# A change to a kernel

A Trainium2 kernel in Tile for eight cores. Each change is traced through the code before it is run; then its result is given, and at the end why.

## The inputs

From the reference program:

~~~python
kernel_name = 'mk_conv_preact_d2_conv_nchw192_b24503'
~~~

The reference program's inputs, by name, type and shape, before any split over the cores:

~~~text
x: bfloat16 [8, 192, 64, 64]
L0_conv_w1: bfloat16 [24, 192]
L0_conv_b1: bfloat16 [24]
L0_conv_a1: bfloat16 [1]
L0_conv_w2: bfloat16 [24, 192]
L0_conv_b2: bfloat16 [24]
L0_conv_a2: bfloat16 [1]
L0_conv_wa: bfloat16 [192, 192]
L0_conv_ba: bfloat16 [192]
L0_conv_aa: bfloat16 [1]
L1_conv_m0: bfloat16 [192, 3, 1]
L1_conv_m1: bfloat16 [192, 3, 3]
L1_conv_m2: bfloat16 [192, 3, 3]
L1_conv_m3: bfloat16 [192, 1, 3]
L1_conv_b0: bfloat16 [192, 3, 1]
L1_conv_b1: bfloat16 [192, 3, 1]
L1_conv_b2: bfloat16 [192, 3, 1]
L1_conv_b3: bfloat16 [192, 1, 1]
L1_conv_f0: bfloat16 [192, 3, 1]
L1_conv_f1: bfloat16 [192, 3, 1]
L1_conv_f2: bfloat16 [192, 3, 1]
~~~

## The kernel

This version passes the check below. Parts that the changes do not touch are left out, as marked.

~~~python
from contextlib import ExitStack
import ml_dtypes
import numpy as np
import concourse.bass as bass
from concourse import mybir
BF = mybir.dt.bfloat16
F = mybir.dt.float32
I32 = mybir.dt.int32
AF = mybir.ActivationFunctionType
ALU = mybir.AluOpType
# ... lines 11 to 19 stand in the diff
def _chan(t, r):
    c = r % 42
    if t < 4:
        return 42 * t + c
    if t < 8:
        return 168 + 6 * (t - 4) + c % 6
    return 168 + c if c < 24 else None
SEL = []
for _t in range(NSET):
    for _h in range(2):
        if any(_chan(_t, r) is not None and _chan(_t, r) // 96 == _h for r in range(42)):
            SEL.append((_t, _h))
def _consts():
    p96 = np.arange(96)
    g96 = (p96[:, None] // 6 == p96[None, :] // 6).astype(np.float32) / (6.0 * 4096)
    r = np.arange(126)
    mask = (r[:, None] % 42 == np.arange(42)[None, :]).astype(np.float32)
    big = np.zeros((128, 128 + 96 + 128 + 42 + 4), np.float32)
    big[:, 0:128] = np.eye(128, dtype=np.float32)
    big[:96, 128:224] = g96
    q = np.arange(128)
    krow = (q % 64 >= 32) & (q % 64 < 56)
    big[:, 224:352] = (krow[:, None] & krow[None, :] & (q[:, None] % 64 == q[None, :] % 64)) / 4096.0
    big[:126, 352:394] = mask
    for i in range(4):
        big[:, 394 + i] = (q // 32 == i) & (q % 32 < 24)
    sel = np.zeros((96, len(SEL), 126), np.float32)
    for n, (t, h) in enumerate(SEL):
        for rr in range(126):
# ... lines 49 to 55 stand in the diff
    out = outs[0]
    v, s, g, te, sy = nc.vector, nc.scalar, nc.gpsimd, nc.tensor, nc.sync
    big, sel = _consts()
    cdram = nc.inline_tensor(big, name="ktable")
# ... lines 60 to 66 stand in the diff
        C = cp.tile([128, big.shape[1]], F, name="C")
        SL = cp.tile([96, len(SEL), 126], F, name="SL")
        identb = cp.tile([128, 128], BF, name="identb")
        selb = cp.tile([128, 4], BF, name="selb")
        XR = cp.tile([126, 4, 4096], BF, name="XR")
        XS = cp.tile([126, 5, 512], BF, name="XS")
        x2pack = cp.tile([126, NPACK, 512], BF, name="x2pack")
        RW = cp.tile([126, NSET, 16], F, name="RW")
        WX = cp.tile([128, 2, NSET, 126], BF, name="WX")
# ... lines 76 to 82 stand in the diff
        ident = C[:, 0:128]
        g96 = C[:96, 128:224]
        kmean = C[:, 224:352]
        mask42 = C[:126, 352:394]
        with ExitStack() as att:
            ap = att.enter_context(tc.sbuf_pool(name="att", bufs=1))
            X = ap.tile([97, 2, 4096], BF, name="X")
            Q = ap.tile([128, 4096], BF, name="Q")
            K = ap.tile([128, 4096], BF, name="K")
            V = ap.tile([128, 32, 193], BF, name="V")
            xh = x.rearrange("(h p) n -> p h n", p=96)
# ... lines 94 to 100 left out
            for k in range(4):
                eng = sy if k % 2 == 0 else s
                eng.dma_start(out=X[0:96, :, k * 1024 : (k + 1) * 1024], in_=xh[:, :, k * 1024 : (k + 1) * 1024])
            sy.dma_start(out=wan[:], in_=ins["L0_conv_wa"].rearrange("(h p) c -> p h c", p=96))
            sy.dma_start(out=C[:], in_=cdram[:, :])
            sy.dma_start(out=w1n[0:24, :], in_=ins["L0_conv_w1"][:, :])
            sy.dma_start(out=w1n[32:56, :], in_=ins["L0_conv_w2"][:, :])
            sy.dma_start(out=X[96:97, :, :].rearrange("p a b -> p (a b)"), in_=odram[:, :])
            sy.dma_start(out=bar[96:97, 0:24], in_=ins["L0_conv_b1"][:].unsqueeze(0))
            sy.dma_start(out=bar[96:97, 32:56], in_=ins["L0_conv_b2"][:].unsqueeze(0))
            sy.dma_start(out=bar[96:97, 64:256], in_=ins["L0_conv_ba"][:].unsqueeze(0))
            for i in range(4):
                a = ins["L0_conv_" + ("a1", "a2")[i % 2]]
                g.dma_start(out=al[32 * i : 32 * i + 32, 0:1], in_=a[:].unsqueeze(0).to_broadcast([32, 1]))
            g.dma_start(out=al[:, 1:2], in_=ins["L0_conv_aa"][:].unsqueeze(0).to_broadcast([128, 1]))
            R = ap.tile([96, 2, 43], BF, name="R")
            col = 0
            with nc.allow_non_contiguous_dma(reason="small parameter rows"):
                for nm, wd in (("m0", 3), ("m1", 9), ("m2", 9), ("m3", 3), ("f0", 3), ("f1", 3), ("f2", 3), ("b0", 3), ("b1", 3), ("b2", 3), ("b3", 1)):
                    g.dma_start(out=R[:, :, col : col + wd], in_=ins["L1_conv_" + nm].rearrange("(h p) a b -> p h (a b)", p=96))
                    col += wd
            g.dma_start(out=SL[:].rearrange("p a b -> p (a b)"), in_=sdram[:, :])
            st1 = ap.tile([96, 2, 6, 6], F, name="st1")
# ... lines 124 to 149 stand in the diff
                    te.transpose(pt[:, 0:64], w1n[:, 96 * h : 96 * h + 96], identb[:64, :64])
# ... lines 151 to 188 stand in the diff
                        for h in range(2):
                            for c in range(2):
                                o0 = 2048 * c + 1024 * i + 512 * b
                                te.matmul(pq[64 * c : 64 * c + 64, b, :], W[:, h, 0:64], X[:, h, o0 : o0 + 512], start=h == 0, stop=h == 1, skip_group_check=True)
                    src = pq[:].rearrange("p a b -> p (a b)")
# ... lines 194 to 202 stand in the diff
                for hf in range(2):
# ... lines 204 to 247 stand in the diff
                with ExitStack() as sl:
                    lp = sl.enter_context(tc.sbuf_pool(name="slow", bufs=1))
                    lq = sl.enter_context(tc.psum_pool(name="slowp", bufs=1))
                    Qs = lp.tile([128, 4096], BF, name="Qs")
                    mcol = lp.tile([128, 32], F, name="mcol")
                    hb = lp.tile([128, 2, 32], BF, name="hb")
                    hr = lp.tile([32, 2, 128], BF, name="hr")
                    v.tensor_scalar(out=Qs[:], in0=Q[:], scalar1=C[:, 394:395], scalar2=None, op0=ALU.mult)
                    with tc.For_i(0, 32) as i:
                        m2 = lp.tile([128, 2], F, name="m2")
                        for hf in range(2):
                            ps = lq.tile([128, 4, 512], F, name="ps", tag=f"ps{hf}")
                            for b in range(4):
                                te.matmul(ps[:, b, :], Qs[:, bass.ds(i * 128, 128)], K[:, 2048 * hf + 512 * b : 2048 * hf + 512 * b + 512], start=True, stop=True)
                            v.tensor_reduce(out=m2[:, hf : hf + 1], in_=ps[:], axis=AX.XY, op=ALU.max)
                        v.tensor_reduce(out=mcol[:, bass.ds(i, 1)], in_=m2[:], axis=AX.X, op=ALU.max, negate=True)
                    v.tensor_copy(out=hb[:, 0, :], in_=mcol[:])
                    v.tensor_tensor(out=hb[:, 1, :], in0=mcol[:], in1=hb[:, 0, :], op=ALU.subtract)
                    for n in range(2):
                        pt = lq.tile([32, 128], BF, name="pt", tag="ps0")
                        te.transpose(pt[:], hb[:, n, :], identb[:])
                        v.tensor_copy(out=hr[:, n, :], in_=pt[:])
                    for a in range(4):
                        for n in range(2):
                            sy.dma_start(out=Q[32 * a + 24 + n : 32 * a + 25 + n, :].rearrange("p (a b) -> p a b", a=32), in_=hr[:, n, :])
            with ExitStack() as loop:
# ... lines 274 to 276 left out
                mb = loop.enter_context(tc.sbuf_pool(name="mb", bufs=2))
# ... lines 278 to 280 left out
                ON = {}
                def qk(b):
                    nb, m0 = b // 8, (b % 8) * 4
                    St = [sp_.tile([128, 2, 512], F, name="S", tag="S") for _ in range(2)]
                    for i in range(4):
                        te.matmul(
                            St[i // 2][:, i % 2, :],
                            K[32 * i : 32 * i + 32, 128 * (m0 + i) : 128 * (m0 + i) + 128],
                            Q[32 * i : 32 * i + 32, 512 * nb : 512 * nb + 512],
                            start=True, stop=True,
                        )
                    for i in range(2):
                        P = pbuf.tile([128, 2, 512], BF, name="P", tag="P")
                        s.activation(P[:], St[i][:], AF.Exp)
                        Pt[b, i] = P
                def pvm(b):
                    nb, m0 = b // 8, (b % 8) * 4
                    if m0 == 0:
                        acc[nb] = [accp.tile([128, 512], F, name=f"acc{i}", tag=f"acc{i}") for i in range(2)]
                        ON[nb] = mb.tile([128, 4, 192], BF, name="on")
                    for pr in range(2):
                        for i in range(4):
                            m = m0 + i
                            for n in range(2):
                                te.matmul(
                                    acc[nb][pr][:, 193 * n : 193 * n + 193],
                                    Pt[b, i // 2][:, i % 2, 256 * pr + 128 * n : 256 * pr + 128 * n + 128],
                                    V[:, m, :],
                                    start=(m == 0 and n == 0), stop=m == 31, skip_group_check=True,
                                )
                        if b % 8 == 7:
                            rec = mb.tile([128, 2], F, name="rec", tag=f"rec{pr}")
# ... lines 313 to 319 stand in the diff
                    for n in range(n0, n1):
# ... lines 321 to 332 stand in the diff
                    for j in range(3):
                        sy.dma_start(out=XR[42 * j : 42 * j + 42, :, cols], in_=x2d[0:168, cols].rearrange("(t p) n -> p t n", p=42))
                        if nb < 7:
                            r0 = 42 * j + 6 * nb
                            sy.dma_start(out=XS[r0 : r0 + 6, 0:4, :], in_=x2d[168:192, cols].rearrange("(t p) n -> p t n", p=6))
                        else:
                            sy.dma_start(out=XS[42 * j : 42 * j + 24, 4, :], in_=x2d[168:192, cols])
                TB = ap.tile([96, 2, 3, 16], F, name="TB")
                BT = ap.tile([96, 2, 10], F, name="BT")
                BH = ap.tile([96, 2, 20], BF, name="BH")
                g.memset(WX[:], 0.0)
                g.memset(W2[:], 0.0)
# ... lines 345 to 353 stand in the diff
                    r3 = ap.tile([96, 2, 3], F, name="r3")
                    r1 = ap.tile([96, 2, 1], F, name="r1")
                    s0 = sp[:, :, 0:3]
                    b0, b1, b2, b3 = bb[:, :, 0:3], bb[:, :, 3:6], bb[:, :, 6:9], bb[:, :, 9:10]
                    def tt(o_, a, b, op):
                        v.tensor_tensor(out=o_, in0=a, in1=b, op=op)
                    bc = lambda a: a.unsqueeze(1).to_broadcast([96, 3, 3])
                    bj = lambda a: a.unsqueeze(2).to_broadcast([96, 3, 3])
                    for h in range(2):
                        M1 = sp[:, h, 3:12].rearrange("p (i j) -> p i j", i=3)
                        M1t = sp[:, h, 3:12].rearrange("p (i j) -> p j i", i=3)
                        M2 = sp[:, h, 12:21].rearrange("p (i j) -> p i j", i=3)
                        M2t = sp[:, h, 12:21].rearrange("p (i j) -> p j i", i=3)
                        M3 = sp[:, h, 21:24]
                        t_, u_ = TB[:, h], tmp[:, h]
                        tt(t_[:, :, 0:3], M1t, bj(s0[:, h]), ALU.mult)
                        tt(t_[:, :, 3:6], M1t, bj(tf[:, h, 0:3]), ALU.mult)
                        v.tensor_copy(out=t_[:, :, 6:9], in_=M2t)
                        v.tensor_reduce(out=r3[:, h], in_=t_[:, :, 0:3].rearrange("p j i -> p i j"), axis=AX.X, op=ALU.add)
                        v.tensor_scalar(out=BT[:, h, 0:3], in0=r3[:, h], scalar1=-0.5, scalar2=None, op0=ALU.mult)
                        v.tensor_scalar(out=BT[:, h, 3:6], in0=r3[:, h], scalar1=0.5, scalar2=None, op0=ALU.mult)
                        tt(u_, M1, bc(b0[:, h]), ALU.mult)
                        v.tensor_reduce(out=r3[:, h], in_=u_, axis=AX.X, op=ALU.add)
                        tt(t_[:, :, 14], r3[:, h], b1[:, h], ALU.add)
                        tt(u_, M2, bc(t_[:, :, 14]), ALU.mult)
# ... lines 379 to 401 left out
                def biases():
                    T = sp_.tile([20, 2, 1024], BF, name="TB2", tag="S")
# ... lines 404 to 409 left out
                    with nc.allow_non_contiguous_dma(reason="small bias rows"):
                        for k in range(10):
                            if k < 6:
                                dst, c0 = WX[126:128, k // 3], 42 * (k % 3)
                            elif k < 9:
                                dst, c0 = W2[126:128], 42 * (k - 6)
                            else:
                                dst, c0 = W3[126:128, 0], 84
# ... lines 418 to 424 left out
                def weights():
                    mk = mask42.unsqueeze(1).to_broadcast([126, NSET, 42])
                    col = lambda c: RW[:, :, c : c + 1].to_broadcast([126, NSET, 42])
                    for i in range(3):
                        c0 = 42 * i
                        for sd in range(2):
                            g.tensor_tensor(out=WX[0:126, sd, :, c0 : c0 + 42], in0=mk, in1=col(i), op=ALU.mult)
                        g.tensor_tensor(out=W1[:, :, c0 : c0 + 42], in0=mk, in1=col(3 + i), op=ALU.mult)
                        g.tensor_tensor(out=W2[0:126, :, c0 : c0 + 42], in0=mk, in1=col(6 + i), op=ALU.mult)
                    for i in range(2):
                        g.tensor_tensor(out=W3[0:126, i, :, 84:126], in0=mk, in1=col(9 + i), op=ALU.mult)
                with tc.manual_schedule(engines={ENG.PE, ENG.Activation}):
                    LAG = 1
                    for b in range(nbatch + LAG):
# ... lines 439 to 442 left out
                            pvm(d)
                            if d >= 8 and d % 8 == 1:
                                tr(d // 8 - 1)
                                spread(d // 8 - 1)
                        if b == 4:
                            params()
                        if b == 14:
# ... lines 450 to 495 stand in the diff
                    sy.dma_start(out=x2pack[42 * a : 42 * a + 42, p, :], in_=x2d[42 * t : 42 * t + 42, 512 * k : 512 * k + 512])
                elif t < 8:
                    c0 = 168 + 6 * (t - 4)
                    for kk in range(7):
                        r0 = 42 * a + 6 * kk
# ... lines 501 to 511 stand in the diff
                xs = XR[:, t, 512 * k : 512 * k + 512] if t < 4 else XS[:, t - 4, :]
                z = wk.tile([126, 2, 512], F, name="z", tag="z")
                for i in range(2):
                    e = v if u == 0 and i == 1 else g
                    e.tensor_scalar(out=z[:, i, :], in0=xs, scalar1=sz[:, t : t + 1], scalar2=bz[:, i, t : t + 1], op0=ALU.mult, op1=ALU.add)
                v.tensor_scalar(out=xhs[u % 3][0:126, :], in0=xs, scalar1=rs2[:, t : t + 1], scalar2=nm2[:, t : t + 1], op0=ALU.mult, op1=ALU.add)
                ZZ[u] = z
            def f1(u):
                t = UNITS[u][0]
                T0[u] = wk.tile([126, 2, 512], BF, name="T0", tag="T0")
                s.activation(T0[u][:], ZZ[u][:], AF.Tanh)
                P1[u] = p1.tile([126, 2, 512], F, name="P1", tag="P1")
                for i in range(2):
# ... lines 525 to 549 stand in the diff
                return 24 if p == NPACK - 1 else 126
            def f4a(p):
                n = rows(p)
                ps = P3[p]
                lo = wf.tile([126, 512], F, name="lo", tag="lo")
                su = wf.tile([126, 2, 512], F, name="su", tag="su")
                v.tensor_copy(out=lo[:n], in_=ps[:n, 0, :])
                v.scalar_tensor_tensor(out=su[:n, 0, :], in0=ps[:n, 1, :], scalar=-1.0, in1=lo[:n], op0=ALU.mult, op1=ALU.min)
                v.scalar_tensor_tensor(out=su[:n, 1, :], in0=lo[:n], scalar=-1.0, in1=ps[:n, 1, :], op0=ALU.mult, op1=ALU.min)
                FF[p] = su
            def f4s(p):
                n = rows(p)
                sg = wf.tile([126, 2, 512], F, name="sg", tag="sg")
                d = wf.tile([126, 512], F, name="d", tag="d")
                s.activation(sg[:n], FF[p][:n], AF.Sigmoid)
                e = v if p == NPACK - 1 else g
                e.tensor_tensor(out=d[:n], in0=sg[:n, 1, :], in1=sg[:n, 0, :], op=ALU.subtract)
                FF[p] = d
            def f4b(p):
                n = rows(p)
                d = FF[p]
# ... lines 571 to 579 stand in the diff
                        continue
# ... lines 581 to 613 stand in the diff
~~~

## The check

Each version is built for the chip and then run in the instruction-level simulator with its race detector on. The run must end, and the outputs must be finite and agree with the reference within bounds. A version can fail by a data race, a semaphore race, a deadlock, NaN or inf, wrong values, a read of memory that it has not written, or a refusal by the build. The simulator fills memory that was never written with NaN and refuses most reads of bytes that still belong to an earlier tile. Tile gives a tile its slot at its first write; tiles of one tag take their slots in the order in which the code first writes them, while other ready work may be reordered; a deadlock over slots is found when the kernel is built. The race detector takes semaphore waits and drains, with what follows from them, as order. Queue order serves between TensorE's matmuls and transposes, except in the row-tile case below; on another engine it does not order a compute instruction's write after an earlier compute instruction's read, whatever the distance. It also counts as data races, when nothing orders them, two engines on one PSUM bank and 32-partition quadrant, reads included; two matmuls from different row tiles of one tiling mode into one bank and quadrant; and two Pool instructions in which different Q7 cores both read or both write the same 16 partitions, the cores being counted from each operand's start partition. A wait on an engine's compute instruction covers its earlier compute instructions. Most reads of SBUF or PSUM bytes last written under another tensor's name are refused, padding included.

## Change 1, to the kernel above

~~~diff
--- before.py
+++ after.py
@@ -11,9 +11,10 @@
 AX = mybir.AxisListType
 ENG = mybir.EngineType
 NSET = 9
-UNITS = [(t, k) for t in range(4) for k in range(8)] + [(4 + i, 0) for i in range(4)] + [(8, 7)]
+UNITS = [(0, k) for k in range(8)] + [(4 + i, 0) for i in range(4)] + [(t, k) for t in range(1, 4) for k in range(8)] + [(8, 7)]
 NU = len(UNITS)
 NPACK = (NU + 2) // 3
+NDR = 6
 SAFE = 3600.0
 def input_shard_spec():
     return {"x": (("core_a", "core_b", "hbm"), None, None, None)}
@@ -49,7 +50,7 @@
             ch = _chan(t, rr)
             if ch is not None and ch // 96 == h:
                 gbase = (ch % 96) // 6 * 6
-                sel[gbase : gbase + 6, n, rr] = 1.0 / 6.0
+                sel[gbase : gbase + 6, n, rr] = 1.0 / (6.0 * 4096)
     return big, sel.reshape(96, -1)
 def kernel(tc, ins, outs):
     nc = tc.nc
@@ -60,7 +61,7 @@
     sdram = nc.inline_tensor(sel, name="kselect")
     odram = nc.inline_tensor(np.ones((1, 8192), dtype=ml_dtypes.bfloat16), name="kones")
     x = ins["x"].rearrange("b c h w -> (b c) (h w)")
-    outv = out.rearrange("b c h w -> b c (h w)")
+    outc = out.rearrange("b c h w -> c b (h w)")
     with ExitStack() as top:
         cp = top.enter_context(tc.sbuf_pool(name="const", bufs=1))
         dp = top.enter_context(tc.tile_pool(name="dram", bufs=1, space=bass.MemoryType.DRAM))
@@ -76,7 +77,20 @@
         W1 = cp.tile([126, NSET, 126], BF, name="W1")
         W2 = cp.tile([128, NSET, 126], BF, name="W2")
         W3 = cp.tile([128, 2, NSET, 210], BF, name="W3")
-        st2 = cp.tile([96, 2, 9, 6], F, name="st2")
+        st2 = cp.tile([96, 2, 7, 6], F, name="st2")
+        sa2 = cp.tile([96, 2, 2, 2], F, name="sa2")
+        wk = top.enter_context(tc.sbuf_pool(name="l1w", bufs=2))
+        xhs = [cp.tile([128, 512], BF, name=f"xh{i}") for i in range(3)]
+        u1s = [cp.tile([128, 2, 512], BF, name=f"u1{i}") for i in range(4)]
+        mv2 = cp.tile([96, 2, 2], F, name="mv2")
+        me2 = cp.tile([96, 2, 2], F, name="me2")
+        gm2 = cp.tile([126, NSET, 2], F, name="gm2")
+        va2 = cp.tile([126, NSET], F, name="va2")
+        rs2 = cp.tile([126, NSET], F, name="rs2")
+        nm2 = cp.tile([126, NSET], F, name="nm2")
+        sz = cp.tile([126, NSET], F, name="sz")
+        bz = cp.tile([126, 2, NSET], F, name="bz")
+        s.preload_act_table_set("natural_log_exp_and_others")
         x2d = dp.tile([192, 4096], BF, name="x2d")
         mhalf = cp.tile([128, NSET], F, name="mhalf")
         g.memset(mhalf[:], -0.5)
@@ -124,26 +138,52 @@
             mv1 = ap.tile([96, 2, 2], F, name="mv1")
             me1 = ap.tile([96, 2, 2], F, name="me1")
             sa1 = ap.tile([96, 2, 2], F, name="sa1")
-            jk = ap.tile([96, 1024], BF, name="jk")
-            for h in range(2):
-                s.activation(jk[:], X[0:96, h, 1024:2048], AF.Identity, accum_out=sa1[:, h, 0:1])
-                s.activation(jk[:], X[0:96, h, 1024:2048], AF.Square, accum_out=sa1[:, h, 1:2])
-            for n, k in enumerate((0, 1, 4, 5, 6, 7)):
-                for h in range(2):
-                    v.bn_stats(out=st1[:, h, n, :], in_=X[0:96, h, 512 * k : 512 * k + 512])
-            for h in range(2):
-                v.bn_aggr(out=mv1[:, h, :], in_=st1[:, h, :, :])
-            v.tensor_tensor(out=me1[:, :, 1], in0=mv1[:, :, 0], in1=mv1[:, :, 0], op=ALU.mult)
-            v.tensor_tensor(out=me1[:, :, 1], in0=me1[:, :, 1], in1=mv1[:, :, 1], op=ALU.add)
-            v.tensor_copy(out=me1[:, :, 0], in_=mv1[:, :, 0])
-            v.scalar_tensor_tensor(out=me1[:], in0=me1[:], scalar=3072.0, in1=sa1[:], op0=ALU.mult, op1=ALU.add)
+            alf = ap.tile([128, 2], F, name="alf")
+            gm = ap.tile([96, 2, 2], F, name="gm")
+            var1 = ap.tile([96, 2], F, name="var1")
+            rs1 = ap.tile([96, 2], F, name="rs1")
+            nmp = ap.tile([96, 2, 2, 97], BF, name="nmp")
+            nm1 = ap.tile([96, 2], F, name="nm1")
+            g.memset(nmp[:], 0.0)
+            sp = ap.tile([96, 2, 24], F, name="sp")
+            e1 = ap.tile([96, 2, 24], F, name="e1")
+            tf = ap.tile([96, 2, 9], F, name="tf")
+            bb = ap.tile([96, 2, 10], F, name="bb")
+            flag = ap.tile([1, 1], I32, name="flag")
+            g.memset(V[:, :, 192:193], 1.0)
             with ExitStack() as pro:
                 pp = pro.enter_context(tc.psum_pool(name="pro", bufs=2))
                 pb = pro.enter_context(tc.psum_pool(name="prob", bufs=3))
+                pw = pro.enter_context(tc.sbuf_pool(name="prow", bufs=1))
+                rl = pro.enter_context(tc.sbuf_pool(name="rl", bufs=3))
+                W = pw.tile([97, 2, 256], BF, name="W")
+                brow = pw.tile([97, 256], F, name="brow")
+                jk = pw.tile([96, 1024], BF, name="jk")
+                Y32 = pw.tile([128, 2048], F, name="Y32")
+                Yb = pw.tile([128, 2048], BF, name="Yb")
+                SQ = pw.tile([128, 2048], BF, name="SQ")
+                ks = pw.tile([128, 2], F, name="ks")
+                km = pw.tile([128, 1], F, name="km")
+                nmx = pw.tile([128, 2], F, name="nmx")
+                mx2 = pw.tile([1, 2], F, name="mx2")
+                pro.enter_context(tc.manual_schedule(engines={ENG.PE, ENG.Activation, ENG.DVE}))
+                for h in range(2):
+                    s.activation(jk[:], X[0:96, h, 1024:2048], AF.Identity, accum_out=sa1[:, h, 0:1])
+                    s.activation(jk[:], X[0:96, h, 1024:2048], AF.Square, accum_out=sa1[:, h, 1:2])
+                for n, k in enumerate((0, 1, 4, 5, 6, 7)):
+                    for h in range(2):
+                        v.bn_stats(out=st1[:, h, n, :], in_=X[0:96, h, 512 * k : 512 * k + 512])
+                for h in range(2):
+                    v.bn_aggr(out=mv1[:, h, :], in_=st1[:, h, :, :])
                 v.tensor_copy(out=identb[:], in_=ident)
+                v.tensor_tensor(out=me1[:, :, 1], in0=mv1[:, :, 0], in1=mv1[:, :, 0], op=ALU.mult)
+                v.tensor_copy(out=me1[:, :, 0], in_=mv1[:, :, 0])
+                v.tensor_tensor(out=me1[:, :, 1], in0=me1[:, :, 1], in1=mv1[:, :, 1], op=ALU.add)
                 v.tensor_copy(out=selb[:], in_=C[:, 394:398])
-                alf = ap.tile([128, 2], F, name="alf")
+                v.scalar_tensor_tensor(out=me1[:], in0=me1[:], scalar=3072.0, in1=sa1[:], op0=ALU.mult, op1=ALU.add)
                 v.tensor_scalar(out=alf[:], in0=al[:], scalar1=-1.0, scalar2=1.0, op0=ALU.mult, op1=ALU.add)
+                gs = pp.tile([96, 4], F, name="gs", tag="small")
+                te.matmul(gs[:], g96, me1[:].rearrange("p a b -> p (a b)"), start=True, stop=True)
                 pts = []
                 for h in range(2):
                     pt = pb.tile([96, 256], BF, name="pt", tag="big")
@@ -151,38 +191,23 @@
                     for n in range(2):
                         te.transpose(pt[:, 64 + 96 * n : 160 + 96 * n], wan[:, n, 96 * h : 96 * h + 96], identb[:96, :96])
                     pts.append(pt)
-                gs = pp.tile([96, 4], F, name="gs", tag="small")
-                te.matmul(gs[:], g96, me1[:].rearrange("p a b -> p (a b)"), start=True, stop=True)
-                gm = ap.tile([96, 2, 2], F, name="gm")
                 v.tensor_copy(out=gm[:].rearrange("p a b -> p (a b)"), in_=gs[:])
-                var1 = ap.tile([96, 2], F, name="var1")
-                rs1 = ap.tile([96, 2], F, name="rs1")
                 v.tensor_tensor(out=var1[:], in0=gm[:, :, 0], in1=gm[:, :, 0], op=ALU.mult)
+                v.tensor_scalar(out=nm1[:], in0=gm[:, :, 0], scalar1=-1.0, scalar2=None, op0=ALU.mult)
                 v.tensor_tensor(out=var1[:], in0=gm[:, :, 1], in1=var1[:], op=ALU.subtract)
+                v.tensor_copy(out=nmp[:, :, 0, 96], in_=nm1[:])
                 v.tensor_scalar(out=var1[:], in0=var1[:], scalar1=0.0, scalar2=1e-5, op0=ALU.max, op1=ALU.add)
                 g.tensor_tensor(out=rs1[:], in0=var1[:], in1=mhalf[:96, 0:2], op=ALU.pow)
-                nmp = ap.tile([96, 2, 2, 97], BF, name="nmp")
-                nm1 = ap.tile([96, 2], F, name="nm1")
-                g.memset(nmp[:], 0.0)
-                v.tensor_scalar(out=nm1[:], in0=gm[:, :, 0], scalar1=-1.0, scalar2=None, op0=ALU.mult)
-                v.tensor_copy(out=nmp[:, :, 0, 96], in_=nm1[:])
                 v.tensor_tensor(out=nmp[:, :, 1, 96], in0=nm1[:], in1=nmp[:, :, 0, 96], op=ALU.subtract)
-                W = ap.tile([97, 2, 256], BF, name="W")
                 for h in range(2):
                     v.tensor_scalar(out=W[0:96, h, :], in0=pts[h][:], scalar1=rs1[:, h : h + 1], scalar2=None, op0=ALU.mult)
                 pbv = pp.tile([97, 256], F, name="pbv", tag="small")
                 for i in range(4):
                     h, l = i // 2, i % 2
                     te.matmul(pbv[:], nmp[:, h, l, :], W[0:96, h, :], start=i == 0, stop=i == 3)
-                brow = ap.tile([97, 256], F, name="brow")
                 v.tensor_tensor(out=brow[96:97, :], in0=pbv[96:97, :], in1=bar[96:97, :], op=ALU.add)
                 v.tensor_copy(out=W[96:97, 0, :], in_=brow[96:97, :])
                 v.tensor_tensor(out=W[96:97, 1, :], in0=brow[96:97, :], in1=W[96:97, 0, :], op=ALU.subtract)
-                Y32 = ap.tile([128, 2048], F, name="Y32")
-                Yb = ap.tile([128, 2048], BF, name="Yb")
-                SQ = ap.tile([128, 2048], BF, name="SQ")
-                ks = ap.tile([128, 2], F, name="ks")
-                rl = pro.enter_context(tc.sbuf_pool(name="rl", bufs=4))
                 for i in range(2):
                     pq = pb.tile([128, 2, 512], F, name="pq", tag="big")
                     for b in range(2):
@@ -194,9 +219,33 @@
                     r = rl.tile([128, 1024], F, name="r", tag="r")
                     s.activation(r[:], src, AF.Relu, scale=-1.0)
                     v.scalar_tensor_tensor(out=Y32[:, 1024 * i : 1024 * i + 1024], in0=r[:], scalar=alf[:, 0:1], in1=src, op0=ALU.mult, op1=ALU.add, accum_out=ks[:, i : i + 1])
+                pvt = {}
+                def vmm(i):
+                    pvt[i] = pb.tile([128, 2, 512], F, name="pv", tag="big")
+                    for b in range(4):
+                        m = 4 * i + b
+                        dst = pvt[i][:, b // 2, 192 * (b % 2) : 192 * (b % 2) + 192]
+                        for h in range(2):
+                            te.matmul(dst, X[:, h, 128 * m : 128 * m + 128], W[:, h, 64:256], start=(h == 0 and b % 2 == 0), stop=h == 1, skip_group_check=True)
+                def vout(i):
+                    src = pvt[i][:, :, 0:384]
+                    r = rl.tile([128, 1024], F, name="r", tag="r")
+                    rv = r[:, 0:768].rearrange("p (a c) -> p a c", a=2)
+                    dst = V[:, 4 * i : 4 * i + 4, 0:192].rearrange("p (a b) c -> p a b c", a=2)
+                    if i in (3, 6):
+                        q = rl.tile([128, 1024], F, name="q", tag="q", bufs=1)
+                        s.activation(rv, src, AF.Identity)
+                        g.tensor_scalar(out=q[:, 0:768], in0=r[:, 0:768], scalar1=0.0, scalar2=alf[:, 1:2], op0=ALU.min, op1=ALU.mult)
+                        g.tensor_tensor(out=dst, in0=r[:, 0:768].rearrange("p (a b c) -> p a b c", a=2, b=2), in1=q[:, 0:768].rearrange("p (a b c) -> p a b c", a=2, b=2), op=ALU.subtract)
+                        return
+                    s.activation(rv, src, AF.Relu, scale=-1.0)
+                    v.scalar_tensor_tensor(
+                        out=dst, in0=rv.rearrange("p a (b c) -> p a b c", b=2), scalar=alf[:, 1:2],
+                        in1=src.rearrange("p a (b c) -> p a b c", b=2), op0=ALU.mult, op1=ALU.add,
+                    )
+                vmm(0)
                 pk = pp.tile([128, 2], F, name="pk", tag="small")
                 te.matmul(pk[:], kmean, ks[:], start=True, stop=True)
-                km = ap.tile([128, 1], F, name="km")
                 v.tensor_reduce(out=km[:], in_=pk[:], axis=AX.X, op=ALU.add)
                 for i in range(2):
                     v.tensor_scalar(out=Yb[:, 1024 * i : 1024 * i + 1024], in0=Y32[:, 1024 * i : 1024 * i + 1024], scalar1=km[:], scalar2=None, op0=ALU.subtract)
@@ -204,44 +253,31 @@
                     for a in range(4):
                         for D, b, eng in ((K, 32, sy), (Q, 0, g)):
                             eng.dma_start(out=D[32 * a : 32 * a + 32, 2048 * hf : 2048 * hf + 2048], in_=Yb[b + 64 * hf : b + 64 * hf + 32, :])
+                vmm(1)
+                vmm(2)
+                vout(0)
                 s.activation(SQ[:], Yb[:], AF.Square)
-                for i in range(8):
-                    pv = pb.tile([128, 2, 512], F, name="pv", tag="big")
-                    for b in range(4):
-                        m = 4 * i + b
-                        dst = pv[:, b // 2, 192 * (b % 2) : 192 * (b % 2) + 192]
-                        for h in range(2):
-                            te.matmul(dst, X[:, h, 128 * m : 128 * m + 128], W[:, h, 64:256], start=(h == 0 and b % 2 == 0), stop=h == 1, skip_group_check=True)
-                    src = pv[:, :, 0:384]
-                    r = rl.tile([128, 1024], F, name="r", tag="r")
-                    rv = r[:, 0:768].rearrange("p (a c) -> p a c", a=2)
-                    s.activation(rv, src, AF.Relu, scale=-1.0)
-                    v.scalar_tensor_tensor(
-                        out=V[:, 4 * i : 4 * i + 4, 0:192].rearrange("p (a b) c -> p a b c", a=2),
-                        in0=rv.rearrange("p a (b c) -> p a b c", b=2), scalar=alf[:, 1:2],
-                        in1=src.rearrange("p a (b c) -> p a b c", b=2), op0=ALU.mult, op1=ALU.add,
-                    )
-                g.memset(V[:, :, 192:193], 1.0)
+                vout(1)
+                vmm(3)
                 pn = pp.tile([128, 16, 4], F, name="pn", tag="small")
                 for i in range(16):
                     te.matmul(pn[:, i, :], SQ[:, 128 * i : 128 * i + 128], selb[:], start=True, stop=True, skip_group_check=True)
-                nmx = ap.tile([128, 2], F, name="nmx")
                 v.tensor_reduce(out=nmx[:], in_=pn[:].rearrange("p i (h q) -> p q i h", h=2), axis=AX.XY, op=ALU.max)
                 pf = pp.tile([1, 2, 128], F, name="pf", tag="small")
                 for n in range(2):
                     te.transpose(pf[:, n, :], nmx[:, n : n + 1], ident)
-                mx2 = ap.tile([1, 2], F, name="mx2")
-                flag = ap.tile([1, 1], I32, name="flag")
+                vout(2)
                 v.tensor_reduce(out=mx2[:], in_=pf[:], axis=AX.X, op=ALU.max)
                 v.tensor_tensor(out=mx2[:, 0:1], in0=mx2[:, 0:1], in1=mx2[:, 1:2], op=ALU.mult)
                 v.tensor_scalar(out=flag[:], in0=mx2[:, 0:1], scalar1=SAFE, scalar2=None, op0=ALU.is_gt)
-                sp = ap.tile([96, 2, 24], F, name="sp")
-                e1 = ap.tile([96, 2, 24], F, name="e1")
-                tf = ap.tile([96, 2, 9], F, name="tf")
-                bb = ap.tile([96, 2, 10], F, name="bb")
+                for i in range(4, 8):
+                    vmm(i)
+                    vout(i - 1)
+                vout(7)
                 v.scalar_tensor_tensor(out=e1[:], in0=R[:, :, 0:24], scalar=-1.0, in1=R[:, :, 0:24], op0=ALU.mult, op1=ALU.min)
+                v.tensor_scalar(out=tf[:], in0=R[:, :, 24:33], scalar1=40.0, scalar2=-40.0, op0=ALU.min, op1=ALU.max)
                 s.activation(e1[:], e1[:], AF.Exp)
-                s.activation(tf[:], R[:, :, 24:33], AF.Tanh)
+                s.activation(tf[:], tf[:], AF.Exp, scale=2.0)
                 s.activation(e1[:], e1[:], AF.Ln, bias=1.0)
             unsafe = nc.values_load(flag[0:1, 0:1], min_val=0, max_val=1)
             with tc.If(unsafe > 0):
@@ -313,7 +349,10 @@
                             a2 = acc[nb][pr][:, 0:386].rearrange("p (a b) -> p a b", a=2)
                             v.reciprocal(out=rec[:], in_=a2[:, :, 192])
                             for n in range(2):
-                                v.tensor_scalar(out=ON[nb][:, 2 * pr + n, :], in0=a2[:, n, 0:192], scalar1=rec[:, n : n + 1], scalar2=None, op0=ALU.mult)
+                                if nb == 7 and n == 1:
+                                    s.activation(ON[nb][:, 2 * pr + n, :], a2[:, n, 0:192], AF.Identity, scale=rec[:, n : n + 1])
+                                else:
+                                    v.tensor_scalar(out=ON[nb][:, 2 * pr + n, :], in0=a2[:, n, 0:192], scalar1=rec[:, n : n + 1], scalar2=None, op0=ALU.mult)
                 def tr(nb, prs=(0, 1)):
                     T = sp_.tile([128, 2, 512], F, name="T", tag="S")
                     n0, n1 = 2 * prs[0], 2 * prs[-1] + 2
@@ -321,12 +360,17 @@
                         for h in range(2):
                             te.matmul(T[0:96, h, 128 * n : 128 * n + 128], ON[nb][:, n, 96 * h : 96 * h + 96], identb[:], start=n == n0, stop=n == n1 - 1, skip_group_check=True)
                     c0, c1 = 128 * n0, 128 * n1
+                    sls = [X[0:96, h, 512 * nb + c0 : 512 * nb + c1] for h in range(2)]
+                    if nb < 7:
+                        for h in range(2):
+                            v.tensor_tensor(out=sls[h], in0=T[0:96, h, c0:c1], in1=sls[h], op=ALU.add)
+                        for h in range(2):
+                            v.bn_stats(out=st2[:, h, nb, :], in_=sls[h])
+                        return
                     for h in range(2):
-                        sl_ = X[0:96, h, 512 * nb + c0 : 512 * nb + c1]
-                        v.tensor_tensor(out=sl_, in0=T[0:96, h, c0:c1], in1=sl_, op=ALU.add)
-                    for h in range(2):
-                        sl_ = X[0:96, h, 512 * nb + c0 : 512 * nb + c1]
-                        v.bn_stats(out=st2[:, h, nb + (prs == (1,)), :], in_=sl_)
+                        v.scalar_tensor_tensor(out=sls[h], in0=T[0:96, h, c0:c1], scalar=1.0, in1=sls[h], op0=ALU.mult, op1=ALU.add, accum_out=sa2[:, h, prs[0], 0:1])
+                        jk2 = mb.tile([96, 256], BF, name="jk2")
+                        s.activation(jk2[:], sls[h], AF.Square, accum_out=sa2[:, h, prs[0], 1:2])
                 def spread(nb):
                     cols = slice(512 * nb, 512 * nb + 512)
                     sy.dma_start(out=x2d[:, cols].rearrange("(h p) n -> p h n", p=96), in_=X[0:96, :, cols])
@@ -345,9 +389,14 @@
                 g.memset(W3[:], 0.0)
                 g.memset(RW[:], 0.0)
                 g.memset(XS[:, 4, :], 0.0)
+                for t_ in xhs + u1s:
+                    g.memset(t_[96:128], 1.0)
                 tab = dp.tile([192, 3, 16], F, name="tab")
                 btab = dp.tile([20, 192], BF, name="btab")
                 def params():
+                    v.tensor_scalar(out=tf[:], in0=tf[:], scalar1=1.0, scalar2=None, op0=ALU.add)
+                    v.reciprocal(out=tf[:], in_=tf[:])
+                    v.tensor_scalar(out=tf[:], in0=tf[:], scalar1=-2.0, scalar2=1.0, op0=ALU.mult, op1=ALU.add)
                     v.scalar_tensor_tensor(out=sp[:], in0=R[:, :, 0:24], scalar=0.0, in1=e1[:], op0=ALU.max, op1=ALU.add)
                     v.tensor_copy(out=bb[:], in_=R[:, :, 33:43])
                     tmp = ap.tile([96, 2, 3, 3], F, name="tmp")
@@ -450,46 +499,41 @@
                             biases()
                         if b == 18:
                             weights()
+                    for h in range(2):
+                        v.bn_aggr(out=mv2[:, h, :], in_=st2[:, h, :, :])
+                    v.tensor_tensor(out=me2[:, :, 1], in0=mv2[:, :, 0], in1=mv2[:, :, 0], op=ALU.mult)
+                    v.tensor_copy(out=me2[:, :, 0], in_=mv2[:, :, 0])
+                    v.tensor_tensor(out=me2[:, :, 1], in0=me2[:, :, 1], in1=mv2[:, :, 1], op=ALU.add)
                     tr(7, (0,))
+                    v.scalar_tensor_tensor(out=me2[:], in0=me2[:], scalar=3584.0, in1=sa2[:, :, 0, :], op0=ALU.mult, op1=ALU.add)
                     tr(7, (1,))
+                    v.tensor_tensor(out=me2[:], in0=me2[:], in1=sa2[:, :, 1, :], op=ALU.add)
+                    s.preload_act_table_set("sigmoid_and_others")
                     spread(7)
         with ExitStack() as l1:
-            lp = l1.enter_context(tc.sbuf_pool(name="l1c", bufs=1))
-            wk = l1.enter_context(tc.sbuf_pool(name="l1w", bufs=2))
             wf = l1.enter_context(tc.sbuf_pool(name="l1f", bufs=2))
-            xhs = [lp.tile([128, 512], BF, name=f"xh{i}") for i in range(3)]
-            u1s = [lp.tile([128, 2, 512], BF, name=f"u1{i}") for i in range(3)]
-            for t_ in xhs + u1s:
-                g.memset(t_[96:128], 1.0)
-            mv2 = lp.tile([96, 2, 2], F, name="mv2")
-            me2 = lp.tile([96, 2, 2], F, name="me2")
-            gm2 = lp.tile([126, NSET, 2], F, name="gm2")
-            va2 = lp.tile([126, NSET], F, name="va2")
-            rs2 = lp.tile([126, NSET], F, name="rs2")
-            nm2 = lp.tile([126, NSET], F, name="nm2")
-            sz = lp.tile([126, NSET], F, name="sz")
-            bz = lp.tile([126, 2, NSET], F, name="bz")
-            for h in range(2):
-                v.bn_aggr(out=mv2[:, h, :], in_=st2[:, h, :, :])
-            v.tensor_tensor(out=me2[:, :, 1], in0=mv2[:, :, 0], in1=mv2[:, :, 0], op=ALU.mult)
-            v.tensor_tensor(out=me2[:, :, 1], in0=me2[:, :, 1], in1=mv2[:, :, 1], op=ALU.add)
-            v.tensor_copy(out=me2[:, :, 0], in_=mv2[:, :, 0])
-            with tc.psum_pool(name="gp2", bufs=1) as gp2:
-                gs2 = gp2.tile([126, NSET, 2], F, name="gs2")
+            p1 = l1.enter_context(tc.psum_pool(name="p1", bufs=2))
+            p2 = l1.enter_context(tc.psum_pool(name="p2", bufs=1))
+            p3 = l1.enter_context(tc.psum_pool(name="p3", bufs=1))
+            def gn2mm(lo, hi, pool, tag):
+                gs2 = pool.tile([126, NSET, 2], F, name="gs2", tag=tag)
                 for n, (t, h) in enumerate(SEL):
-                    same = [i for i, (t_, _) in enumerate(SEL) if t_ == t]
-                    te.matmul(gs2[:, t, :], SL[:, n, :], me2[:, h, :], start=n == same[0], stop=n == same[-1], skip_group_check=True)
-                for a, b in ((0, 1), (1, NSET)):
-                    v.tensor_copy(out=gm2[:, a:b], in_=gs2[:, a:b])
-                    v.tensor_tensor(out=va2[:, a:b], in0=gm2[:, a:b, 0], in1=gm2[:, a:b, 0], op=ALU.mult)
-                    v.tensor_tensor(out=va2[:, a:b], in0=gm2[:, a:b, 1], in1=va2[:, a:b], op=ALU.subtract)
-                    v.tensor_scalar(out=va2[:, a:b], in0=va2[:, a:b], scalar1=0.0, scalar2=1e-5, op0=ALU.max, op1=ALU.add)
-                    g.tensor_tensor(out=rs2[:, a:b], in0=va2[:, a:b], in1=mhalf[:126, a:b], op=ALU.pow)
-                    v.scalar_tensor_tensor(out=nm2[:, a:b], in0=gm2[:, a:b, 0], scalar=-1.0, in1=rs2[:, a:b], op0=ALU.mult, op1=ALU.mult)
-                    v.tensor_tensor(out=sz[:, a:b], in0=RW[:, a:b, 11], in1=rs2[:, a:b], op=ALU.mult)
-                    for i in range(2):
-                        v.tensor_tensor(out=bz[:, i, a:b], in0=RW[:, a:b, 11], in1=nm2[:, a:b], op=ALU.mult)
-                        v.tensor_tensor(out=bz[:, i, a:b], in0=bz[:, i, a:b], in1=RW[:, a:b, 12 + i], op=ALU.add)
+                    if lo <= t < hi:
+                        same = [i for i, (t_, _) in enumerate(SEL) if t_ == t]
+                        te.matmul(gs2[:, t, :], SL[:, n, :], me2[:, h, :], start=n == same[0], stop=n == same[-1], skip_group_check=True)
+                return gs2
+            def gn2(gs2, a, b):
+                v.tensor_copy(out=gm2[:, a:b], in_=gs2[:, a:b])
+                v.tensor_tensor(out=va2[:, a:b], in0=gm2[:, a:b, 0], in1=gm2[:, a:b, 0], op=ALU.mult)
+                v.tensor_tensor(out=va2[:, a:b], in0=gm2[:, a:b, 1], in1=va2[:, a:b], op=ALU.subtract)
+                v.tensor_scalar(out=va2[:, a:b], in0=va2[:, a:b], scalar1=0.0, scalar2=1e-5, op0=ALU.max, op1=ALU.add)
+                g.tensor_tensor(out=rs2[:, a:b], in0=va2[:, a:b], in1=mhalf[:126, a:b], op=ALU.pow)
+                v.scalar_tensor_tensor(out=nm2[:, a:b], in0=gm2[:, a:b, 0], scalar=-1.0, in1=rs2[:, a:b], op0=ALU.mult, op1=ALU.mult)
+                v.tensor_tensor(out=sz[:, a:b], in0=RW[:, a:b, 11], in1=rs2[:, a:b], op=ALU.mult)
+                for i in range(2):
+                    v.tensor_tensor(out=bz[:, i, a:b], in0=RW[:, a:b, 11], in1=nm2[:, a:b], op=ALU.mult)
+                for i in range(2):
+                    v.tensor_tensor(out=bz[:, i, a:b], in0=bz[:, i, a:b], in1=RW[:, a:b, 12 + i], op=ALU.add)
             for u, (t, k) in enumerate(UNITS):
                 p, a = u // 3, u % 3
                 if t < 4:
@@ -501,11 +545,11 @@
                         sy.dma_start(out=x2pack[r0 : r0 + 6, p, :], in_=x2d[c0 : c0 + 6, 512 * kk : 512 * kk + 512])
                 else:
                     sy.dma_start(out=x2pack[0:24, p, :], in_=x2d[168:192, 3584:4096])
-            recv = dp.tile([NPACK, 8, 126, 512], BF, name="recv")
-            p1 = l1.enter_context(tc.psum_pool(name="p1", bufs=2))
-            p2 = l1.enter_context(tc.psum_pool(name="p2", bufs=1))
-            p3 = l1.enter_context(tc.psum_pool(name="p3", bufs=1))
-            cc = l1.enter_context(tc.collective(replica_groups=[list(range(8))], shared_outs=[recv[:]], sems=NPACK))
+            recv = [
+                dp.tile([8, 126, 512], BF, name=f"recv{p}") if p < NDR else wf.tile([126, 8, 512], BF, name=f"recv{p}", bufs=1)
+                for p in range(NPACK)
+            ]
+            cc = l1.enter_context(tc.collective(replica_groups=[list(range(8))], shared_outs=[r_[:] for r_ in recv], sems=NPACK))
             T0, T1, T2, P1, P2, P3, ZZ, FF = {}, {}, {}, {}, {}, {}, {}, {}
             def f0(u):
                 t, k = UNITS[u]
@@ -525,25 +569,28 @@
                     te.matmul(P1[u][:, i, :], WX[:, i, t, :], xhs[u % 3][:], start=True, stop=False)
                 for i in range(2):
                     te.matmul(P1[u][:, i, :], W1[:, t, :], T0[u][:, i, :], start=False, stop=True)
-            def f2(u):
+            def f2a(u):
                 t = UNITS[u][0]
                 T1[u] = wk.tile([126, 2, 512], BF, name="T1", tag="T1")
                 s.activation(T1[u][:], P1[u][:], AF.Tanh, bias=RW[:, t, 14:15])
-                v.scalar_tensor_tensor(out=u1s[u % 3][0:126], in0=T1[u][:], scalar=RW[:, t, 15:16], in1=P1[u][:], op0=ALU.mult, op1=ALU.add)
+            def f2b(u):
+                t = UNITS[u][0]
+                v.scalar_tensor_tensor(out=u1s[u % 4][0:126], in0=T1[u][:], scalar=RW[:, t, 15:16], in1=P1[u][:], op0=ALU.mult, op1=ALU.add)
                 P2[u] = p2.tile([126, 2, 512], F, name="P2", tag="P2")
                 for i in range(2):
-                    te.matmul(P2[u][:, i, :], W2[:, t, :], u1s[u % 3][:, i, :], start=True, stop=True)
-            def f3(u):
+                    te.matmul(P2[u][:, i, :], W2[:, t, :], u1s[u % 4][:, i, :], start=True, stop=True)
+            def f3a(u):
+                T2[u] = wk.tile([126, 2, 512], BF, name="T2", tag="T2")
+                s.activation(T2[u][:], P2[u][:], AF.Tanh)
+            def f3b(u):
                 t = UNITS[u][0]
                 p, a = u // 3, u % 3
-                T2[u] = wk.tile([126, 2, 512], BF, name="T2", tag="T2")
-                s.activation(T2[u][:], P2[u][:], AF.Tanh)
                 if a == 0:
                     P3[p] = p3.tile([126, 2, 512], F, name="P3", tag="P3")
                 last = a == 2 or u == NU - 1
                 c0 = 84 - 42 * a
                 for i in range(2):
-                    te.matmul(P3[p][:, i, :], W3[:, 0, t, c0 : c0 + 126], u1s[u % 3][:, i, :], start=a == 0, stop=False, skip_group_check=True)
+                    te.matmul(P3[p][:, i, :], W3[:, 0, t, c0 : c0 + 126], u1s[u % 4][:, i, :], start=a == 0, stop=False, skip_group_check=True)
                 for i in range(2):
                     te.matmul(P3[p][:, i, :], W3[0:126, 1, t, c0 : c0 + 126], T2[u][:, i, :], start=False, stop=last, skip_group_check=True)
             def rows(p):
@@ -571,9 +618,15 @@
                 v.scalar_tensor_tensor(out=d[:n], in0=d[:n], scalar=-1.0, in1=d[:n], op0=ALU.mult, op1=ALU.max)
                 o = wf.tile([126, 512], BF, name="o", tag="o")
                 v.scalar_tensor_tensor(out=o[:n], in0=d[:n], scalar=1e-6, in1=x2pack[:n, p, :], op0=ALU.max, op1=ALU.add)
-                rv = recv[p, :, 0:n, :]
-                inc = cc.remote_dma_broadcast_einops(rv, o[:n], remote_sem=cc.sems[p], repeat="R p f -> S R p f")
-                cc.wait_inc(cc.sems[p], inc, acquire=[rv])
+                if p < NDR:
+                    full = recv[p][:, 0:n, :]
+                    rv = full.rearrange("r p f -> p r f")
+                    inc = cc.remote_dma_broadcast_einops(full, o[:n], remote_sem=cc.sems[p], repeat="R p f -> S R p f")
+                else:
+                    full = recv[p][0:n]
+                    rv = full
+                    inc = cc.remote_dma_broadcast_einops(full, o[:n], remote_sem=cc.sems[p], repeat="R p f -> S p R f")
+                cc.wait_inc(cc.sems[p], inc, acquire=[full])
                 for a in range(3):
                     u = 3 * p + a
                     if u >= NU:
@@ -581,33 +634,43 @@
                     t, k = UNITS[u]
                     r0 = 42 * a
                     if t < 4:
-                        sy.dma_start(out=outv[:, 42 * t : 42 * t + 42, 512 * k : 512 * k + 512], in_=recv[p, :, r0 : r0 + 42, :])
+                        sy.dma_start(out=outc[42 * t : 42 * t + 42, :, 512 * k : 512 * k + 512], in_=rv[r0 : r0 + 42, :])
                     elif t < 8:
                         c0 = 168 + 6 * (t - 4)
                         for kk in range(7):
-                            sy.dma_start(out=outv[:, c0 : c0 + 6, 512 * kk : 512 * kk + 512], in_=recv[p, :, r0 + 6 * kk : r0 + 6 * kk + 6, :])
+                            sy.dma_start(out=outc[c0 : c0 + 6, :, 512 * kk : 512 * kk + 512], in_=rv[r0 + 6 * kk : r0 + 6 * kk + 6, :])
                     else:
-                        sy.dma_start(out=outv[:, 168:192, 3584:4096], in_=recv[p, :, 0:24, :])
+                        sy.dma_start(out=outc[168:192, :, 3584:4096], in_=rv[0:24, :])
             with tc.manual_schedule(engines={ENG.PE, ENG.Activation, ENG.DVE}):
+                gn2(gn2mm(0, 1, p2, "P2"), 0, 1)
                 f0(0)
                 f0(1)
                 f1(0)
-                for i in range(NU + 4):
-                    u = i - 2
-                    done = [w // 3 for w in (u,) if 0 <= w < NU and (w % 3 == 2 or w == NU - 1)]
-                    w = i - 3
-                    fin = [w // 3] if 0 <= w < NU and (w % 3 == 2 or w == NU - 1) else []
+                rest = gn2mm(1, NSET, p3, "P3")
+                f1(1)
+                f2a(0)
+                gn2(rest, 1, NSET)
+                f0(2)
+                def packed(u):
+                    return [u // 3] if 0 <= u < NU and (u % 3 == 2 or u == NU - 1) else []
+                for i in range(1, NU + 5):
                     if i + 1 < NU:
                         f1(i + 1)
-                    for p in done:
+                    for p in packed(i - 4):
+                        f4s(p)
+                    if 0 <= i - 2 < NU:
+                        f3a(i - 2)
+                    if i < NU:
+                        f2a(i)
+                    if 0 <= i - 1 < NU:
+                        f2b(i - 1)
+                    for p in packed(i - 3):
                         f4a(p)
-                    if i < NU:
-                        f2(i)
+                    if 0 <= i - 2 < NU:
+                        f3b(i - 2)
                     if i + 2 < NU:
                         f0(i + 2)
-                    if 0 <= i - 1 < NU:
-                        f3(i - 1)
-                    for p in done:
-                        f4s(p)
-                    for p in fin:
+                    for p in packed(i - 5):
                         f4b(p)
+                for p in packed(NU - 1):
+                    f4b(p)
~~~

### Trace

1. Hunks in order.
 - `UNITS` reordered, `NDR = 6`, `sel` divided by 4096 more, `outc` replaces `outv`.
 - `st2` shrinks to 7 groups and `sa2` is new. `wk`, `xhs`, `u1s` (now 4) and the second-norm tiles move to the top; an activation table is preloaded.
 - The prologue goes under `manual_schedule`, with `vmm`/`vout`, a tag `q`, `rl` at 3 buffers, and exp in place of tanh for `tf`.
 - `pvm`, `tr` and `params` change: ScalarE takes part of the normalisation, and `sa2` gets sums for block 7.
 - `gn2mm`/`gn2` use tags `P2` and `P3`.
 - `recv` becomes 13 tiles: 6 in DRAM, 7 in SBUF.
 - `f2`, `f3` and the last loop are split and delayed.

2. Counts. `NU` = 8+4+24+1 = 37 and `NPACK` = 39//3 = 13. The last pack, p = 12, holds only unit 36, `(8,7)`, so `rows(12)` = 24. Units 8 to 11 are t = 4..7, and `x2pack` rows follow `u // 3` and `u % 3` on both load and store. The reorder agrees with itself.

3. Prologue PSUM. `pb` has 3 slots of two banks and `pp` 2 of one: 8 banks. Does any `big` tile wait on a later release? Slots go pt0:0, pt1:1, pq0:2, pq1:0, pv0:1, pv1:2, pv2:0. `vmm(3)` needs pv0's slot, and `vout(0)` stands before it. In the loop `vmm(4)` needs `vout(1)`, and `vmm(7)` needs `vout(4)`, issued at i = 5. Each release is earlier.

4. `vout(3)` and `vout(6)`: ScalarE copies PSUM to `r`, then GpSimd works on `r`, `q` and `V`, all SBUF. The Trainium skill bars GpSimd from PSUM, and no PSUM operand appears here. The value y − (1−a)·min(y,0) equals the other branch's y + (1−a)·relu(−y).

5. `tf`: clipped to ±40, exp(2x) is at most about 5.5e34, finite in fp32. `params` makes 1 − 2/(e+1), which is tanh. No infinity comes from it.

6. Statistics. `tr` for nb 0..6 fills `st2[:, h, nb, :]`; d = 57 gives `tr(6)` inside the loop, so `bn_aggr` reads seven written groups. Block 7 writes `sa2[:, h, 0, :]` and then `sa2[:, h, 1, :]`. `me2` is mean × 3584 plus both, divided by 6·4096 in `sel`. Each addition follows its `tr` call.

7. Space in the last phase: constants and `wk` come to about 107,000 bytes. `wf` has lo 4096, su 8192, sg 8192, d 4096, o 2048 = 26,624, and the seven SBUF receive tiles 57,344. Near 191,000 in all, below about 212,800.

8. `gn2mm(0, 1, p2, "P2")` writes only column 0 and `gn2` reads only 0:1. The `P3` tile gets columns 1..8, and all are written before being read. Both are drained before `P2[0]` and `P3[0]` need the slots.

9. Last loop, slots. At i = 1, `f1(2)` needs `P1[0]`'s slot, whose last reader is `f2b(0)`, written later in that trip. Is this a cycle? `f2b(0)`'s vector instruction needs `T1[0]` from `f2a(0)`, issued before the loop, and a free `u1s[0]`. It sits on VectorE, behind `gn2` and `f0(2)`, neither of which needs `f1(2)`. The tensor queue can wait for it, so no ring forms.
 - Middle trip i = 20: `f1(21)` waits on `f2b(19)` alike. `f2b(19)` writes `u1s[3]`, last read by `f3b(15)` at i = 17. `P2[19]` follows `f3a(18)`, earlier in the trip.
 - `P3`: `f4a(p)` falls at i = 3p+5, just before `f3b(3p+3)` in the same trip.

10. Last trips. `range(1, NU + 5)` is 1..41. Unit 36 has `f3b` at i = 38, `f4a(12)` at 39 and `f4s(12)` at 40. At i = 41, `packed(i - 5)` is `packed(36)`, which is `[12]`, so `f4b(12)` runs inside the loop. After the loop stands `for p in packed(NU - 1): f4b(p)`, again `packed(36)`. `f4b(12)` is therefore traced twice.

11. Is the second call harmless? Numerically, yes: `max(-d, d)` on `d` already made positive changes nothing, and `o` comes out equal. But it issues a second `remote_dma_broadcast_einops` into `recv[12][0:24]` with the same `cc.sems[12]`, followed by a second `wait_inc` and a second output store.

12. Does anything order one core's second broadcast after the others' first use? Suppose core A's second send even waits for A's own first `wait_inc` and store. That wait shows that all cores' first data reached A. It says nothing about core B having finished `sy.dma_start(out=outc[168:192, :, 3584:4096], in_=rv[0:24, :])`. No acknowledgement from B to A is printed between the two calls. So A's write to B's `recv[12]` and B's store reading it have no order, and equal bytes do not supply one.

13. The semaphore shares the weakness: A's second increment at B can arrive before core C's first, filling B's first wait. The skill's DMA page warns of this for two transfers in flight on one semaphore. The data write precedes its own increment, so with cores nearly in step the overlap on bytes comes first. How the collective counts its increments is not printed.

14. Forecast. The earlier parts close. The fault is the repeated `f4b(12)`: a second unacknowledged remote write over a buffer that peers are still reading. A data race is the likeliest first report, with a semaphore race on `cc.sems[12]` next. A pass remains only if the collective holds the second send back in lines not printed.

Verdict before the run: it fails with a data race (chance of passing: 22 in 100).

### Result

The version failed with a data race.

~~~text
concourse.bass_interp.WorkerRaceCondition: Worker process crashed during simulation: 1 (exit code 1), 2 (exit code 1), 4 (exit code 1), 5 (exit code 1), 6 (exit code 1), 7 (exit code 1), 8 (exit code 1)
Worker 1 raised bass_rust.RaceCondition: Multi-core race on recv12_2736: prior op issued by core 0, current op issued by core 7 (detected on core 0)
WRITE(recv12_2736) without proper synchronization with prior op READ(recv12_2736) that updates DMAHW6_88 to 592, but this WRITE only waited on DMAHW6_88 >= 464. The prior op is SDMA packets on HWDGE queue of SP (qSPDynamicHW) engines 0,1,2,3,4,5,6,7,8,9,10,11 (#284 on engine 0).
Prior Instruction I-3882 :  SP DMACopy wait:S[DMAHW6_88]>=576 out=[dt.bfloat16@out_set+691712:[[4096, 24], [786432, 8], [1, 512]]] in=[dt.bfloat16@recv12_2736_set:[[4096, 24], [512, 8], [1, 512]]] queue=qSPDynamicHW mode=Copy oob_is_err=True cce_op=AluOpType.bypass single_packet=False ant_dge_precooked=True  update:S[DMAHW6_88]+=16 layer=timed_kernel
Current Instruction I-3886 :  PL RemoteDMABroadcastHostgenTriggerAnt wait:S[DVE_88]>=358 out=[dt.bfloat16@recv12_2736_set:[[4096, 24], [1, 4096]]] in=[dt.bfloat16@o_3884_set:[[512, 24], [1, 512]]] contiguous_bytes=1024 remote_sem=113 remote_sem_name=collective_12_88 local_sem_update=SyncUpdate(sync_type='semaphore', id=141, ant_name='DMAHOSTGEN2_88', update_mode='sem-add-imm', update_value=16, update_reg=None) src_stride_d=0 src_stride_i=262144 src_stride_j=0 dst_stride_s=1024 dst_stride_i=262144 dst_stride_j=0 dim_i=24 dim_j=1 dst_shared=False cce=0 cce_dtype=0 replica_group_size=8 port_peer_ [cut]
Prior Instruction Traceback:
File "kernel.py", line 674, in kernel
f4b(p)
File "kernel.py", line 643, in f4b
sy.dma_start(out=outc[168:192, :, 3584:4096], in_=rv[0:24, :])
~~~

## Trying a fix

Steps 10 to 12 found this fault. The message's prior read I-3882 is the `outc[168:192, :, 3584:4096]` store from `recv12_2736`, and I-3886 is the repeated `f4b(12)` broadcast into it. The repair must send pack 12 once. The loop's i = 41 already does, so the trailing loop goes.

~~~diff
--- before.py
+++ after.py
@@ -673,4 +673,2 @@
                     for p in packed(i - 5):
                         f4b(p)
-                for p in packed(NU - 1):
-                    f4b(p)
~~~

`range(1, NU + 5)` ends at i = 41, where `packed(36)` gives pack 12, so all 13 packs still get exactly one `f4b`. Each receive tile then has one broadcast, one announced count and its own semaphore. The build and the simulation already reached this late instruction. What remains is a wrong value or a race hidden behind the crash, such as in the reordered units, `sa2` or the exp form of tanh; the trace found those sound. Chance of passing: 88 in 100.

The patched version passed the check.

The run confirms that one broadcast for pack 12 is enough: with `f4b(12)` left at i = 41, the whole changed kernel passes the check, though the patched version was not run on a chip. The patch cures the fault, adds no wait and gives up no part of the change, since the deleted call repeated work already done. No other pack was sent twice. No hunk was tested alone.

## Why change 1 failed

The deciding rule is that a remote write needs an order after the peer's read of the same bytes. It comes from the race report and from what `cc.wait_inc` does: by default it executes nothing and holds back the same core's later accesses of the acquired buffer, not a peer's.

Before the change `range(NU + 4)` ended at i = 37 + 4 - 1 = 40, `fin` named pack 12 only at i = 39, and no call stood after the loop. Each receive area was written by one round of broadcasts, so nothing had to follow a peer's store.

On a chip the reported pair changes no byte that the store reads, because the second `o` equals the first (not run). The early count of step 13 is a separate danger, and equal bytes do not remove it.

The trace in hindsight. The forecast was right, and for the real cause. Step 10 decided it, and step 12 named the kind of pair reported: a second remote write against a peer's output store.

The recounts agree: 37 units, 13 packs, 24 rows in the last pack, 26,624 and 57,344 bytes, and `f4a(12)`, `f4s(12)`, `f4b(12)` first at 39, 40, 41.

The failing run settles step 14's doubt: no unseen line held the second send back. Step 13's guess that the byte overlap would come first agrees with the report. Its semaphore fault on `cc.sems[12]` was not reported; the patched version lacks its ground, having one broadcast per slot.

To carry over. When a software pipeline's trip count is lengthened, run the last trips by hand and check that tail calls after the loop do not repeat a stage. A repeated broadcast into one receive buffer needs an order after every peer's read, which the sender's `cc.wait_inc` for the first broadcast does not give.
